# A change to a kernel

A Trainium2 kernel in Tile for eight cores. Each change is traced through the code before it is run; then its result is given, and at the end why.

## The inputs

From the reference program:

~~~python
kernel_name = 'mk_prb_d1_jaxref_r8_56cd9b'
~~~

The reference program's inputs, by name, type and shape, before any split over the cores:

~~~text
L0_attn_query: bfloat16 [16, 512, 128]
L0_attn_W_qkv: bfloat16 [384, 128]
L0_attn_b_qkv: bfloat16 [384]
L0_attn_W_out: bfloat16 [128, 128]
L0_attn_b_out: bfloat16 [128]
L0_attn_quantum_weights: bfloat16 [4, 8, 8]
L0_attn_photonic_phases: bfloat16 [16, 128]
L0_attn_entanglement_gates: bfloat16 [3, 8, 4]
L0_attn_superposition_logits: bfloat16 [4]
L0_ffn_Wg: bfloat16 [128, 8]
L0_ffn_W1: bfloat16 [8, 128, 512]
L0_ffn_b1: bfloat16 [8, 512]
L0_ffn_W2: bfloat16 [8, 512, 128]
L0_ffn_b2: bfloat16 [8, 128]
~~~

## The kernel

This version passes the check below.

~~~python
import math
import concourse.bass as bass
import concourse.tile as tile
from concourse import mybir
from concourse.libnrt import PhysicalAddress, get_dma_mask_from_physical, logical_to_physical_core_id
from concourse.masks import make_identity
F32 = mybir.dt.float32
BF16 = mybir.dt.bfloat16
U16 = mybir.dt.uint16
I32 = mybir.dt.int32
AF = mybir.ActivationFunctionType
OP = mybir.AluOpType
AX = mybir.AxisListType
PI = math.pi
def input_shard_spec():
    return {"L0_attn_query": (("core_a", "core_b", "hbm"), None, None)}
def kernel(tc: tile.TileContext, ins: dict, outs: list) -> None:
    nc = tc.nc
    v, s, g, t, sy = nc.vector, nc.scalar, nc.gpsimd, nc.tensor, nc.sync
    ins = {k: h[:] for k, h in ins.items()}
    x = ins["L0_attn_query"].flatten_outer_dims()
    out = outs[0][:].flatten_outer_dims()
    with (
        tc.tile_pool(name="con", bufs=1) as con,
        tc.tile_pool(name="wk", bufs=2) as wk,
        tc.tile_pool(name="hp", bufs=2, space=bass.MemoryType.PSUM) as hp,
        tc.tile_pool(name="fp", bufs=2, space=bass.MemoryType.PSUM) as fp,
        tc.tile_pool(name="ap", bufs=4, space=bass.MemoryType.PSUM) as ap,
    ):
        def C(shape, dt, name, tag=None):
            return con.tile(shape, dt, name=name, tag=tag or name)
        idf = C([128, 128], F32, "idf")
        make_identity(nc, idf[:])
        idb = C([128, 128], BF16, "idb")
        v.tensor_copy(idb[:], idf[:])
        xr = C([128, 8, 128], BF16, "xr")
        xv = x.rearrange("(r q) c -> r q c", q=8)
        for k in range(4):
            (sy if k % 2 == 0 else s).dma_start(out=xr[k * 32:k * 32 + 32], in_=xv[k * 32:k * 32 + 32])
        gt = C([128, 3, 8, 4], BF16, "gt")
        sy.dma_start(out=gt[:].rearrange("p a b c -> p (a b c)"),
                     in_=ins["L0_attn_entanglement_gates"].rearrange("a b c -> (a b c)").partition_broadcast(128))
        qwt = C([128, 4, 64], BF16, "qwt")
        sy.dma_start(out=qwt[:].rearrange("p a b -> p (a b)"),
                     in_=ins["L0_attn_quantum_weights"].rearrange("a b c -> (a b c)").partition_broadcast(128))
        ph = C([128, 1], BF16, "ph")
        pp = ins["L0_attn_photonic_phases"]
        sy.dma_start(out=ph[:], in_=bass.AP(pp.tensor, pp.offset, [[0, 8], [129, 16], [1, 1]]))
        wqkv = C([128, 3, 128], BF16, "wqkv")
        sy.dma_start(out=wqkv[:], in_=ins["L0_attn_W_qkv"].rearrange("(k p) c -> p k c", p=128))
        bq = C([1, 384], BF16, "bq")
        sy.dma_start(out=bq[:], in_=ins["L0_attn_b_qkv"].unsqueeze(0))
        wg16 = C([128, 8], BF16, "wg16")
        sy.dma_start(out=wg16[:], in_=ins["L0_ffn_Wg"])
        b1 = C([8, 512], BF16, "b1")
        sy.dma_start(out=b1[:], in_=ins["L0_ffn_b1"])
        b2 = C([64, 128], BF16, "b2")
        b2i = ins["L0_ffn_b2"]
        sy.dma_start(out=b2[:], in_=bass.AP(b2i.tensor, b2i.offset, [[128, 8], [0, 8], [1, 128]]))
        sl = C([128, 4], BF16, "sl")
        sy.dma_start(out=sl[:], in_=ins["L0_attn_superposition_logits"].partition_broadcast(128))
        wout = C([128, 128], BF16, "wout")
        sy.dma_start(out=wout[:], in_=ins["L0_attn_W_out"])
        bo = C([1, 128], BF16, "bo")
        sy.dma_start(out=bo[:], in_=ins["L0_attn_b_out"].unsqueeze(0))
        w1 = C([128, 8, 512], BF16, "w1")
        w1d = ins["L0_ffn_W1"].rearrange("e c h -> c e h")
        w2 = C([128, 8, 4, 128], BF16, "w2")
        w2d = ins["L0_ffn_W2"].rearrange("e (p b) c -> p e b c", b=4)
        for e in range(0, 8, 2):
            sy.dma_start(out=w1[:, e:e + 2, :], in_=w1d[:, e:e + 2, :])
            sy.dma_start(out=w2[:, e:e + 2], in_=w2d[:, e:e + 2])
        z0 = C([128, 1], F32, "z0")
        v.memset(z0[:], 0.0)
        z1 = C([128, 1], F32, "z1")
        s.activation(z1[:], z0[:], AF.Sqrt)
        eps = C([128, 1], F32, "eps")
        v.memset(eps[:], 1e-5)
        ones = C([1, 128], BF16, "ones")
        g.memset(ones[:], 1.0)
        qbd = C([128, 2, 4, 8, 128], BF16, "qbd")
        mg = C([128, 4], F32, "mg")
        v.tensor_reduce(out=mg[:], in_=idf[:].rearrange("p (a g d) -> p g a d", a=2, g=4), axis=AX.XY, op=OP.add)
        mq = C([128, 8], F32, "mq")
        v.tensor_reduce(out=mq[:], in_=idf[:].rearrange("p (h q j) -> p q h j", h=2, q=8), axis=AX.XY, op=OP.add)
        md = C([128, 8], F32, "md")
        v.tensor_reduce(out=md[:], in_=idf[:].rearrange("p (q d) -> p q d", q=8), axis=AX.X, op=OP.add)
        def rsqrt(dst, a, n, its=2):
            yy = wk.tile([128, n], F32, name="yy", tag="yy%d" % n, bufs=1)
            v.tensor_scalar(dst.bitcast(I32), a.bitcast(I32), 1, None, OP.logical_shift_right)
            v.tensor_scalar(dst.bitcast(I32), dst.bitcast(I32), -1.0, 1597463007.0, OP.mult, OP.add)
            for _ in range(its):
                v.tensor_tensor(yy[:], dst, dst, OP.mult)
                v.scalar_tensor_tensor(yy[:], yy[:], -0.5, a, OP.mult, OP.mult)
                v.scalar_tensor_tensor(dst, yy[:], 1.5, dst, OP.add, OP.mult)
        st = C([128, 8, 6], F32, "st")
        mv = C([128, 8, 2], F32, "mv")
        for b in range(8):
            v.bn_stats(st[:, b, :], xr[:, b, :])
        for b in range(8):
            v.bn_aggr(mv[:, b, :], st[:, b, :])
        rstd = C([128, 8], F32, "rstd")
        ve = C([128, 8], F32, "ve")
        s.activation(ve[:], mv[:, :, 1], AF.Sqrt, bias=eps[:])
        v.reciprocal(rstd[:], ve[:])
        nmr = C([128, 8], F32, "nmr")
        v.scalar_tensor_tensor(nmr[:], mv[:, :, 0], -1.0, rstd[:], OP.mult, OP.mult)
        xn = C([128, 8, 128], F32, "xn")
        for b in range(8):
            if b % 2 == 0:
                v.tensor_scalar(xn[:, b, :], xr[:, b, :], mv[:, b, 0:1], rstd[:, b:b + 1], OP.subtract, OP.mult)
            else:
                lni = s.activation(xn[:, b, :], xr[:, b, :], AF.Identity, bias=nmr[:, b:b + 1], scale=rstd[:, b:b + 1])
        wqkT = C([128, 256], BF16, "wqkT")
        wvT = C([128, 128], F32, "wvT")
        wps = ap.tile([128, 3, 128], BF16, name="wps", tag="a")
        for k in range(3):
            t.transpose(wps[:, k, :], wqkv[:, k, :], idb[:])
        s.copy(wqkT[:], wps[:, 0:2, :].rearrange("p a b -> p (a b)"))
        s.copy(wvT[:], wps[:, 2, :])
        wg = C([128, 8], F32, "wg")
        v.tensor_copy(wg[:], wg16[:])
        b1p = hp.tile([128, 4, 8], BF16, name="b1p", tag="h")
        b1r = b1[:].rearrange("e (p b) -> e b p", b=4)
        for hb in range(4):
            t.transpose(b1p[:, hb, :], b1r[:, hb, :], idb[0:8, 0:8])
        b1t = C([128, 4, 8], F32, "b1t")
        v.tensor_copy(b1t[:], b1p[:])
        mk = C([64, 8], F32, "mk")
        v.tensor_reduce(out=mk[:], in_=idf[0:64, 0:64].rearrange("p (e q) -> p q e", e=8), axis=AX.X, op=OP.add)
        xT32 = C([128, 1024], F32, "xT32")
        xT16 = C([128, 1024], BF16, "xT16")
        xg32 = xT32[:].rearrange("c (p g) -> c g p", g=8)
        xg16 = xT16[:].rearrange("c (p g) -> c g p", g=8)
        for hh in range(2):
            xp = ap.tile([128, 4, 128], F32, name="xp", tag="a")
            for b in range(4):
                t.transpose(xp[:, b, :], xn[:, hh * 4 + b, :], idf[:])
            xci = s.copy(xT16[:, hh * 512:hh * 512 + 512], xp[:].rearrange("p a b -> p (a b)"))
            v.tensor_copy(xT32[:, hh * 512:hh * 512 + 512], xp[:].rearrange("p a b -> p (a b)"))
        ang = C([128, 91], F32, "ang")
        phf = C([128, 1], F32, "phf")
        v.tensor_copy(phf[:], ph[:])
        hp2 = C([128, 3, 7], F32, "hp2")
        v.tensor_scalar_mul(hp2[:], gt[:, :, 0:7, 1], 0.5)
        ht2 = C([128, 3, 7], F32, "ht2")
        v.tensor_scalar_mul(ht2[:], gt[:, :, 0:7, 0], 0.5)
        dl = C([128, 2, 6], F32, "dl")
        v.tensor_tensor(dl[:], hp2[:, 0:2, 1:7], hp2[:, 1:3, 0:6], OP.subtract)
        for c in range(2):
            ph_c = -c * PI / 2
            v.tensor_scalar(ang[:, c * 7:c * 7 + 7], hp2[:, 0, :], -1.0, ph_c, OP.mult, OP.add)
            a7 = ang[:, 14:18].rearrange("p (k c) -> p k c", c=2)
            v.tensor_scalar(a7[:, :, c], hp2[:, 1:3, 6], -1.0, ph_c, OP.mult, OP.add)
            v.memset(ang[:, 18 + c:19 + c], ph_c)
            ad = ang[:, 20:44].rearrange("p (k c h) -> p k c h", k=2, c=2)
            v.tensor_scalar_add(ad[:, :, c, :], dl[:], ph_c)
            al = ang[:, 44:86].rearrange("p (c k i) -> p c k i", c=2, k=3)
            v.tensor_scalar_add(al[:, c], ht2[:], -(1 - 2 * c) * PI / 4)
        v.tensor_scalar(ang[:, 0:20], ang[:, 0:20], phf[:], None, OP.add)
        v.tensor_scalar_mul(ang[:, 86:87], phf[:], 2.0)
        v.tensor_scalar_add(ang[:, 87:91], qwt[:, :, 0], -PI / 2)
        rr = C([128, 91], F32, "rr")
        v.tensor_scalar_add(ang[:], ang[:], PI / 2)
        MG = 12582912.0
        v.tensor_scalar(rr[:], ang[:], 1.0 / (2 * PI), MG, OP.mult, OP.add)
        v.tensor_scalar_add(rr[:], rr[:], -MG)
        v.scalar_tensor_tensor(ang[:], rr[:], -2 * PI, ang[:], OP.mult, OP.add)
        PIF = 3.1415925
        v.tensor_scalar(ang[:], ang[:], PIF, -PIF, OP.min, OP.max)
        T = C([128, 91], F32, "T")
        with tc.issue_after(xci.ins):
            sin = s.activation(T[:], ang[:], AF.Sin)
        lam = C([128, 2, 3, 7], F32, "lam")
        v.tensor_scalar(lam[:].rearrange("p a b c -> p (a b c)"), T[:, 44:86], math.sqrt(2.0), -1.0, OP.mult, OP.add)
        le0 = C([128, 2, 7], F32, "le0")
        v.tensor_tensor(le0[:], lam[:, :, 0, :], T[:, 0:14].rearrange("p (c i) -> p c i", c=2), OP.mult)
        Td = T[:, 20:44].rearrange("p (k c h) -> p k c h", k=2, c=2)
        nsd = C([128, 2, 6], F32, "nsd")
        v.tensor_scalar_mul(nsd[:], Td[:, :, 1, :], -1.0)
        kap = C([128, 4], F32, "kap")
        v.tensor_tensor(kap[:], T[:, 87:91], T[:, 87:91], OP.mult)
        v.tensor_scalar(kap[:], kap[:], -0.0225, 0.0625, OP.mult, OP.add)
        dg = C([128, 2, 3, 6, 128], BF16, "dg", "D9")
        def diag(k):
            for h in range(6):
                g.tensor_scalar(dg[:, k, 0, h, :], idb[:], Td[:, k, 0, h:h + 1], 1.0, OP.mult, OP.mult)
                g.tensor_scalar(dg[:, k, 1, h, :], idb[:], Td[:, k, 1, h:h + 1], 1.0, OP.mult, OP.mult)
                g.tensor_scalar(dg[:, k, 2, h, :], idb[:], nsd[:, k, h:h + 1], 1.0, OP.mult, OP.mult)
        diag(0)
        diag(1)
        dg7 = C([128, 4, 128], BF16, "dg7")
        for j in range(4):
            g.tensor_scalar(dg7[:, j, :], idb[:], T[:, 14 + j:15 + j], 1.0, OP.mult, OP.mult)
        qk16 = C([128, 16, 8, 16], BF16, "qk16", "Q4")
        sq = C([128, 8, 256], F32, "sq", "S16")
        ss = C([128, 8, 16], F32, "ss")
        nr = C([128, 8, 16], F32, "nr")
        pjs = []
        for pr in range(4):
            pj = ap.tile([128, 2, 256], F32, name="pj", tag="a")
            pjs.append(pj)
            t.matmul(pj[:], ones[:], bq[:, 0:256].unsqueeze(1).to_broadcast([1, 2, 256]), start=True, stop=False)
            for bb in range(2):
                t.matmul(pj[:, bb, :], xg16[:, pr * 2 + bb], wqkT[:], start=False, stop=(bb == 1))
            s.activation(sq[:, pr * 2:pr * 2 + 2, :], pj[:], AF.Square)
            ssr = v.tensor_reduce(out=ss[:, pr * 2:pr * 2 + 2, :],
                            in_=sq[:, pr * 2:pr * 2 + 2, :].rearrange("p b (h d) -> p b h d", d=16), axis=AX.X, op=OP.add)
        tmp = C([128, 8, 1024], BF16, "tmp")
        gate, last = [sin], [sin]
        def experts():
            def second(n, e, hT):
                fo = fp.tile([128, 512], F32, name="fo", tag="f")
                for hb in range(4):
                    t.matmul(fo[:], w2[:, e, hb, :], hT[:, hb, :], start=(hb == 0), stop=(hb == 3))
                v.tensor_tensor(tmp[:, e, n * 512:n * 512 + 512], fo[:], cwB[:, e, n * 512:n * 512 + 512], OP.mult)
            prev = None
            for n in range(2):
                for e in range(8):
                    w1r = w1[:, e, :].rearrange("c (p b) -> c b p", b=4)
                    hT = wk.tile([128, 4, 512], BF16, name="hT", bufs=3)
                    with tc.issue_after(gate[0].ins):
                        for hb in range(4):
                            hps = hp.tile([128, 512], F32, name="hps", tag="h")
                            t.matmul(hps[:], w1r[:, hb, :], xT16[:, n * 512:n * 512 + 512], start=True, stop=True)
                            last[0] = s.activation(hT[:, hb, :], hps[:], AF.Gelu, bias=b1t[:, hb, e:e + 1])
                    if prev:
                        second(*prev)
                    prev = (n, e, hT)
                    yield
            second(*prev)
        ffn = experts()
        def pump(n=1):
            for _ in range(n):
                next(ffn, None)
        pump()
        gps = fp.tile([128, 8, 8], F32, name="gps", tag="f")
        for q in range(8):
            t.matmul(gps[:, q, :], xT32[:, q * 128:q * 128 + 128], wg[:], start=True, stop=True)
        vn = C([128, 8, 128], F32, "vn")
        sqv = C([128, 8, 128], F32, "sqv")
        ssv = C([128, 8, 8], F32, "ssv")
        nrv = C([128, 8, 8], F32, "nrv")
        for hh in range(2):
            pv = fp.tile([128, 4, 128], F32, name="pv", tag="f")
            t.matmul(pv[:], ones[:], bq[:, 256:384].unsqueeze(1).to_broadcast([1, 4, 128]), start=True, stop=False)
            for b in range(4):
                t.matmul(pv[:, b, :], xg32[:, hh * 4 + b], wvT[:], start=False, stop=(b == 3))
            s.copy(vn[:, hh * 4:hh * 4 + 4, :], pv[:])
            s.activation(sqv[:, hh * 4:hh * 4 + 4, :], pv[:], AF.Square)
        ssf = ss[:].rearrange("p a b -> p (a b)")
        v.tensor_scalar_max(ssf, ssf, 1e-24)
        rsqrt(nr[:].rearrange("p a b -> p (a b)"), ssf, 128)
        for pr in range(4):
            qkm = v.tensor_tensor(qk16[:, :, pr * 2:pr * 2 + 2, :].rearrange("p h b d -> p b h d"),
                            pjs[pr][:].rearrange("p b (h d) -> p b h d", d=16),
                            nr[:, pr * 2:pr * 2 + 2, :].unsqueeze(3).to_broadcast([128, 2, 16, 16]), OP.mult)
        with tc.issue_after(qkm.ins):
            gs = C([128, 8, 8], F32, "gs")
            v.tensor_copy(gs[:], gps[:])
            m1 = C([128, 8], F32, "m1")
            m2 = C([128, 8], F32, "m2")
            v.tensor_reduce(out=m1[:], in_=gs[:], axis=AX.X, op=OP.max)
            eq = C([128, 8, 8], F32, "eq")
            v.tensor_tensor(eq[:], gs[:], m1[:].unsqueeze(2).to_broadcast([128, 8, 8]), OP.is_equal)
            v.scalar_tensor_tensor(gs[:], eq[:], -1e30, gs[:], OP.mult, OP.add)
            v.tensor_reduce(out=m2[:], in_=gs[:], axis=AX.X, op=OP.max)
            eq2 = C([128, 8, 8], F32, "eq2")
            v.tensor_tensor(eq2[:], gs[:], m2[:].unsqueeze(2).to_broadcast([128, 8, 8]), OP.is_equal)
            v.tensor_tensor(m1[:], m1[:], m2[:], OP.subtract)
            s.activation(m1[:], m1[:], AF.Tanh, scale=0.5)
            v.tensor_scalar(m1[:], m1[:], 0.5, 0.5, OP.mult, OP.add)
            v.tensor_scalar(m2[:], m1[:], -1.0, 1.0, OP.mult, OP.add)
            cw = C([128, 8, 8], F32, "cw")
            cwq = cw[:].rearrange("p e q -> p q e")
            v.tensor_tensor(eq[:], eq[:], m1[:].unsqueeze(2).to_broadcast([128, 8, 8]), OP.mult)
            v.tensor_tensor(eq2[:], eq2[:], m2[:].unsqueeze(2).to_broadcast([128, 8, 8]), OP.mult)
            cwi = v.tensor_tensor(cwq, eq[:], eq2[:], OP.add)
            cwp = fp.tile([64, 128], F32, name="cwp", tag="f")
            t.transpose(cwp[:], cw[:].rearrange("p e q -> p (e q)"), idf[:])
            cwT = C([64, 128], BF16, "cwT")
            s.copy(cwT[:], cwp[:])
            cwd = tc.dram_tile([64, 128], BF16, name="cwd")
            sy.dma_start(out=cwd[:, :], in_=cwT[:])
            cwB = C([128, 8, 1024], BF16, "cwB", "S16")
            for e in range(0, 8, 2):
                sy.dma_start(out=cwB[:, e:e + 2].rearrange("p e m -> p (e m)"),
                             in_=cwd[e * 8:e * 8 + 16, :].rearrange("a b -> (a b)").partition_broadcast(128))
        with tc.issue_after(cwi.ins):
            for hh in range(2):
                v.tensor_reduce(out=ssv[:, hh * 4:hh * 4 + 4, :],
                                in_=sqv[:, hh * 4:hh * 4 + 4, :].rearrange("p b (h d) -> p b h d", d=16), axis=AX.X, op=OP.add)
            ssvf = ssv[:].rearrange("p a b -> p (a b)")
            v.tensor_scalar_max(ssvf, ssvf, 1e-24)
            rsqrt(nrv[:].rearrange("p a b -> p (a b)"), ssvf, 64)
        X = C([128, 8, 2, 128], BF16, "X", "xn")
        X2 = C([128, 7, 256], BF16, "X2")
        for hh in range(2):
            xp2 = ap.tile([128, 4, 2, 128], BF16, name="xp2", tag="a")
            for h4 in range(4):
                h = hh * 4 + h4
                for w in range(2):
                    t.transpose(xp2[:, h4, w, :], qk16[:, w * 8 + h].rearrange("p g d -> p (g d)"), idb[:])
            v.tensor_copy(X[:, hh * 4:hh * 4 + 4], xp2[:])
            n = 4 - hh
            s.activation(X2[:, hh * 4:hh * 4 + n, :], xp2[:, 0:n].rearrange("p a b c -> p a (b c)"), AF.Square)
        pump(2)
        Y3 = C([128, 2, 3, 8, 128], BF16, "Y3")
        Xf = X[:].rearrange("p h w q -> p h (w q)")
        groups = ((0, 4), (4, 7))
        def group_tiles(name, n):
            return [wk.tile([128, n, h1 - h0, 256], BF16, name="%s%d" % (name, gi), bufs=1) for gi, (h0, h1) in enumerate(groups)]
        F = group_tiles("F", 2)
        Y = wk.tile([128, 2, 7, 256], BF16, name="Y")
        for gi, (h0, h1) in enumerate(groups):
            for c in range(2):
                for i in range(h0, h1):
                    (v, g)[c].tensor_scalar(F[gi][:, c, i - h0, :], X2[:, i, :], le0[:, c, i:i + 1],
                                            T[:, c * 7 + i:c * 7 + i + 1], OP.mult, OP.add)
            for c in range(2):
                v.tensor_tensor(Y[:, c, h0:h1], F[gi][:, c], Xf[:, h0 + 1:h1 + 1, :], OP.mult)
        sg = C([128, 8, 16], F32, "sg")
        vs = C([128, 8, 8, 16], BF16, "vs")
        for k in range(2):
            S2 = group_tiles("S2", 2)
            ct = group_tiles("ct", 1)
            F = group_tiles("F", 2)
            for gi, (h0, h1) in enumerate(groups):
                s.activation(S2[gi][:].rearrange("p c h n -> p c (h n)"),
                             Y[:, :, h0:h1, :].rearrange("p c h n -> p c (h n)"), AF.Square)
                v.tensor_tensor(ct[gi][:, 0], S2[gi][:, 0], S2[gi][:, 1], OP.add)
                for c in range(2):
                    for i in range(h1 - h0):
                        fi = (v, g)[c].tensor_scalar(F[gi][:, c, i, :], ct[gi][:, 0, i, :],
                                                     lam[:, c, k + 1, h0 + i:h0 + i + 1], 1.0, OP.mult, OP.add)
            Yn = wk.tile([128, 2, 7, 256], BF16, name="Y") if k == 0 else None
            pump()
            for i0 in (0, 2, 4):
                gi, o = (0, i0) if i0 < 4 else (1, i0 - 4)
                for c in range(2):
                    z = ap.tile([128, 2, 256], F32, name="z", tag="a")
                    for ii in range(2):
                        h = i0 + ii
                        t.matmul(z[:, ii, :], dg[:, k, c, h, :], Y[:, 0, h + 1, :], start=True, stop=False)
                        t.matmul(z[:, ii, :], dg[:, k, 2 if c == 0 else 0, h, :], Y[:, 1, h + 1, :], start=False, stop=True)
                    if k == 0:
                        v.tensor_tensor(Yn[:, c, i0:i0 + 2, :], F[gi][:, c, o:o + 2, :], z[:], OP.mult)
                    else:
                        for w in range(2):
                            v.tensor_tensor(Y3[:, w, c, i0:i0 + 2, :], F[gi][:, c, o:o + 2, w * 128:w * 128 + 128],
                                            z[:, :, w * 128:w * 128 + 128], OP.mult)
            z = ap.tile([128, 2, 256], F32, name="z", tag="a")
            for c in range(2):
                zl = t.matmul(z[:, c, :], dg7[:, k * 2 + c, :], Xf[:, 7, :], start=True, stop=True)
            if k == 0:
                v.tensor_tensor(Yn[:, :, 6, :], F[1][:, :, 2, :], z[:], OP.mult)
            else:
                for w in range(2):
                    v.tensor_tensor(Y3[:, w, 0:2, 6, :], F[1][:, :, 2, w * 128:w * 128 + 128],
                                    z[:, :, w * 128:w * 128 + 128], OP.mult)
            Y = Yn
            with tc.issue_after(fi.ins):
                for hh in range(2):
                    b4 = slice(hh * 4, hh * 4 + 4)
                    if k == 0:
                        g.tensor_tensor(vn[:, b4].rearrange("p b (h d) -> p b h d", d=16),
                                        vn[:, b4].rearrange("p b (h d) -> p b h d", d=16),
                                        nrv[:, b4].unsqueeze(3).to_broadcast([128, 4, 8, 16]), OP.mult)
                        v.tensor_reduce(out=sg[:, b4], in_=vn[:, b4].rearrange("p b (h d) -> p b d h", d=16), axis=AX.X, op=OP.add)
                        v.tensor_scalar(sg[:, b4], sg[:, b4], 0.0, 2.0, OP.is_ge, OP.mult)
                        v.tensor_scalar_add(sg[:, b4], sg[:, b4], -1.0)
                    else:
                        g.tensor_tensor(vs[:, :, b4].rearrange("p h g d -> p g h d"),
                                        vn[:, b4].rearrange("p g (h d) -> p g h d", d=16),
                                        sg[:, b4].unsqueeze(2).to_broadcast([128, 4, 8, 16]), OP.mult)
            pump()
        for w in range(2):
            for c in range(2):
                v.tensor_scalar(Y3[:, w, c, 7, :], X[:, 7, w, :], T[:, 18 + c:19 + c], None, OP.mult)
        v.tensor_scalar_mul(Y3[:, 1, 2], Y3[:, 1, 0], -1.0)
        for g4 in range(4):
            if g4 == 3:
                g.tensor_scalar(qbd[:, :, g4], Y3[:, 0, 0:2], mg[:, g4:g4 + 1], 1.0, OP.mult, OP.mult)
            else:
                v.tensor_scalar(qbd[:, :, g4], Y3[:, 0, 0:2], mg[:, g4:g4 + 1], None, OP.mult)
        with tc.issue_after(zl.ins):
            VL = C([128, 8, 2, 8, 8], BF16, "VL")
            vp = ap.tile([128, 8, 128], BF16, name="vp", tag="a")
            for h in range(8):
                t.transpose(vp[:, h, :], vs[:, h].rearrange("p g d -> p (g d)"), idb[:])
            vpr = vp[:].rearrange("p j (q x hf) -> p hf x q j", q=8, hf=2)
            for hf in range(2):
                s.copy(VL[:, :, hf], vpr[:, hf])
        wor = C([128, 8, 128], BF16, "wor")
        wor8 = C([128, 8, 8, 16], BF16, "wor8")
        v.tensor_copy(wor8[:], wout[:].rearrange("o (i d) -> o i d", d=16).unsqueeze(2).to_broadcast([128, 8, 8, 16]))
        for hh in range(2):
            wops = ap.tile([128, 4, 128], F32, name="wops", tag="a")
            for i4 in range(4):
                i = hh * 4 + i4
                t.matmul(wops[:, i4, :], wor8[:, i].rearrange("o q d -> o (q d)"), idb[:], start=True, stop=True)
            v.tensor_scalar(wor[:, hh * 4:hh * 4 + 4], wops[:], T[:, 86:87], None, OP.mult)
        slm = C([128, 1], F32, "slm")
        v.tensor_reduce(out=slm[:], in_=sl[:], axis=AX.X, op=OP.max)
        sup = C([128, 4], F32, "sup")
        v.tensor_scalar(sup[:], sl[:], slm[:], None, OP.subtract)
        e6 = C([128, 4], F32, "e6")
        sm = C([128, 1], F32, "sm")
        e12 = C([128, 1], F32, "e12")
        v.memset(e12[:], 1e-12)
        def soft(sb, after):
            sqs = sqss[sb]
            A = wk.tile([128, 32, 8], F32, name="A", bufs=2)
            sqv = sqs[:].rearrange("p g a b c -> p (g a) b c")
            v.tensor_tensor(A[:], sqv[:, :, 0, :], sqv[:, :, 1, :], OP.add)
            mx = wk.tile([128, 32], F32, name="mx", bufs=2)
            v.tensor_reduce(out=mx[:], in_=A[:], axis=AX.X, op=OP.max)
            v.tensor_tensor(A[:], A[:], mx[:].unsqueeze(2).to_broadcast([128, 32, 8]), OP.subtract)
            E_ = wk.tile([128, 4, 32, 8], F32, name="E_", tag="Y")
            Z = wk.tile([128, 128], F32, name="Z", bufs=2)
            with tc.issue_after(after.ins):
                for c in range(4):
                    ei = s.activation(E_[:, c], A[:], AF.Exp, scale=kap[:, c:c + 1])
            Ev = E_[:].rearrange("p c n j -> p (c n) j")
            v.tensor_reduce(out=Z[:], in_=Ev, axis=AX.X, op=OP.add)
            v.reciprocal(Z[:], Z[:])
            evi = v.tensor_tensor(Ev, Ev, Z[:].unsqueeze(2).to_broadcast([128, 128, 8]), OP.mult)
            if sb == 0:
                with tc.issue_after(ei.ins):
                    ei = s.activation(sup[:], sup[:], AF.Exp)
                    with tc.issue_after(evi.ins):
                        v.tensor_reduce(out=sm[:], in_=sup[:], axis=AX.X, op=OP.add)
                        v.reciprocal(sm[:], sm[:])
                        v.tensor_scalar(sup[:], sup[:], sm[:], None, OP.mult)
                        v.tensor_scalar_mul(e6[:], sup[:], 1e-6)
            return Ev, ei
        def root(Ev, after):
            w16 = wk.tile([128, 4, 2, 128], BF16, name="w16", bufs=2)
            with tc.issue_after(after.ins):
                r = s.activation(w16[:].rearrange("p a b c -> p (a b c)"), Ev.rearrange("p a b -> p (a b)"), AF.Sqrt, bias=e12[:])
            w16s.append(w16)
            return r
        K3 = Y3[:, 1]
        sqss, w16s = [], []
        for sb in range(2):
            sqs = C([128, 2, 16, 2, 8], F32, "sqs%d" % sb, ("X2", "sqv")[sb])
            sqss.append(sqs)
            sps = [ap.tile([128, 16, 16], F32, name="sp%d" % gh, tag="a") for gh in range(2)]
            for col in range(16):
                if sb == 0 and col % 8 == 4:
                    pump()
                if sb == 1 and col == 4:
                    pump()
                hf, q = col // 8, col % 8
                for cc in range(2):
                    for tt in range(4):
                        p = q * 16 + sb * 8 + tt * 2 + hf
                        for gh in range(2):
                            lo = gh * 64
                            sl_ = t.matmul(sps[gh][tt * 32:tt * 32 + 32, col, :],
                                     qbd[lo:lo + 64, cc, :, :, p].rearrange("p a b -> p (a b)"),
                                     K3[lo:lo + 64, cc:cc + 2, :, p], start=(cc == 0), stop=(cc == 1))
            for gh in range(2):
                sqa = s.activation(sqs[:, gh].rearrange("p a b c -> p (a b c)"), sps[gh][:].rearrange("p a b -> p (a b)"), AF.Square)
            if sb == 0:
                Ev0, gate[0] = soft(0, sqa)
            else:
                r0 = root(Ev0, last[0])
                Ev1, ei = soft(1, r0)
                gate[0] = root(Ev1, ei)
            if sb == 0:
                with tc.issue_after(sl_.ins):
                    VT = C([128, 8, 128], BF16, "VT", "Q4")
                    vp2 = ap.tile([128, 8, 128], BF16, name="vp2", tag="a")
                    for k in range(8):
                        t.transpose(vp2[:, k, :], VL[:, k].rearrange("p a b c -> p (a b c)"), idb[:])
                    v.tensor_copy(VT[:], vp2[:])
                    Vb = C([128, 64, 8, 16], BF16, "Vb")
                    for q in range(8):
                        g.tensor_scalar(Vb[:, :, q, :], VT[:].rearrange("p a (b d) -> p (a b) d", d=16), mq[:, q:q + 1], 1.0,
                                        OP.mult, OP.mult)
        wob = C([128, 8, 8, 128], BF16, "wob", "qbd")
        for q in range(8):
            g.tensor_scalar(wob[:, :, q, :], wor[:], md[:, q:q + 1], 1.0, OP.mult, OP.mult)
        b2x = C([64, 8, 128], BF16, "b2x")
        for q in range(8):
            g.tensor_scalar(b2x[:, q], b2[:], mk[:, q:q + 1], 1.0, OP.mult, OP.mult)
        am = C([128, 4, 2, 512], BF16, "am", "D9")
        for sb in range(2):
            w16 = w16s[sb]
            wT = C([128, 4, 2, 128], BF16, "wT%d" % sb, ("xn", "vn")[sb])
            wp = ap.tile([128, 4, 2, 128], BF16, name="wp", tag="a")
            for c in range(4):
                for gh in range(2):
                    t.transpose(wp[:, c, gh, :], w16[:, c, gh, :], idb[:])
                v.tensor_scalar(wT[:, c], wp[:, c], sup[:, c:c + 1], None, OP.mult)
            Wb = wk.tile([128, 4, 4, 2, 64], BF16, name="Wb", tag=("F0", "S20")[sb], bufs=1)
            for th in range(2):
                wvs = [ap.tile([128, 4, 2, 8, 8], F32, name="wv%d" % hf, tag="a") for hf in range(2)]
                for t2 in range(2):
                    for gg in range(8):
                        for hf in range(2):
                            lo = hf * 64
                            tt = th * 2 + t2
                            o = tt * 32 + (gg % 4) * 8
                            t.matmul(wvs[hf][:, :, t2, gg, :],
                                     Vb[lo:lo + 64, (sb * 4 + tt) * 8 + gg].rearrange("p a b -> p (a b)"),
                                     wT[lo:lo + 64, :, gg // 4, o:o + 8], start=True, stop=True)
                for hf in range(2):
                    s.copy(Wb[:, :, th * 2:th * 2 + 2, hf, :], wvs[hf][:].rearrange("p c t g i -> p c t (g i)"))
            Wi = Wb[:].rearrange("p c t f u -> p c (t f u)").bitcast(U16)
            amb = am[:, :, sb]
            ami = amb.bitcast(U16)
            v.tensor_scalar(ami, Wi, 0x7FFF, None, OP.bitwise_and)
            v.tensor_scalar(Wi, Wi, 0x8000, None, OP.bitwise_and)
            for c in range(4):
                v.tensor_scalar(amb[:, c], amb[:, c], e6[:, c:c + 1], sup[:, c:c + 1], OP.max, OP.min)
            v.tensor_tensor(ami, ami, Wi, OP.bitwise_or)
            v.tensor_tensor(amb[:, 0:2], amb[:, 0:2], amb[:, 2:4], OP.add)
            v.tensor_tensor(amb[:, 0], amb[:, 0], amb[:, 1], OP.add)
        for _ in ffn:
            pass
        outr = out.rearrange("(k r q) c -> r k q c", k=8, q=8)
        yo = [C([128, 512], BF16, "yo%d" % n) for n in range(2)]
        ev = [C([128, 8, 512], BF16, "ev%d" % n, ("Vb", "Y3")[n]) for n in range(2)]
        with tc.collective(replica_groups=[list(range(8))], shared_outs=[e_[:] for e_ in ev], sems=2) as cc:
            yps = [ap.tile([128, 4, 128], F32, name="yp", tag="a") for n in range(2)]
            def add(n, es):
                for e in es:
                    for q4 in range(4):
                        m = (n * 4 + q4) * 128
                        t.matmul(yps[n][:, q4, :], tmp[:, e, m:m + 128], idb[:], start=False, stop=False)
            for n in range(2):
                t.matmul(yps[n][:], ones[:], bo[:].unsqueeze(1).to_broadcast([1, 4, 128]), start=True, stop=False)
                t.matmul(yps[n][:], cwT[:], b2x[:, n * 4:n * 4 + 4], start=False, stop=False)
                t.matmul(yps[n][:], idb[:], xr[:, n * 4:n * 4 + 4, :], start=False, stop=False)
                add(n, range(8 - n))
            ms = am[:, 0].rearrange("p s (r i) -> p (s r) i", i=8)
            for n in range(2):
                if n == 1:
                    add(1, [7])
                for i in range(8):
                    t.matmul(yps[n][:], ms[:, :, i], wob[:, i, n * 4:n * 4 + 4, :], start=False, stop=(i == 7))
                v.tensor_copy(yo[n][:], yps[n][:].rearrange("p q c -> p (q c)"))
            for arm in tc.SwitchCoreId([mybir.EngineType.Pool, mybir.EngineType.SP]):
                rank = arm.logical % 8
                root = PhysicalAddress.from_phys(logical_to_physical_core_id(arm.logical - rank, arm.node_id_4) % 128,
                                                 node_id=arm.node_id_4)
                for n in range(2):
                    cc.remote_dma(ev[n][:, rank, :], yo[n][:], remote_sem=cc.sems[n], pid=root.pnc, routing_id=root.rid,
                                  dma_engine_mask=get_dma_mask_from_physical(arm.pa.phys, root.phys))
                if rank == 0:
                    for n in range(2):
                        peers = [PhysicalAddress.from_phys(logical_to_physical_core_id(arm.logical + r, arm.node_id_4) % 128,
                                                           node_id=arm.node_id_4) for r in range(8)]
                        inc = sum(get_dma_mask_from_physical(p.phys, root.phys).bit_count() for p in peers)
                        cc.wait_inc(cc.sems[n], inc, acquire=[ev[n][:]])
                        sy.dma_start(out=outr[:, :, n * 4:n * 4 + 4, :], in_=ev[n][:].rearrange("r k (q c) -> r k q c", q=4))
~~~

## The check

Each version is built for the chip and then run in the instruction-level simulator with its race detector on. The run must end, and the outputs must be finite and agree with the reference within bounds. A version can fail by a data race, a semaphore race, a deadlock, NaN or inf, wrong values, a read of memory that it has not written, or a refusal by the build. The simulator fills memory that was never written with NaN and refuses most reads of bytes that still belong to an earlier tile. Tile gives a tile its slot at its first write; tiles of one tag take their slots in the order in which the code first writes them, while other ready work may be reordered; a deadlock over slots is found when the kernel is built.

## Change 1, to the kernel above

~~~diff
--- before.py
+++ after.py
@@ -181,17 +181,30 @@
         kap = C([128, 4], F32, "kap")
         v.tensor_tensor(kap[:], T[:, 87:91], T[:, 87:91], OP.mult)
         v.tensor_scalar(kap[:], kap[:], -0.0225, 0.0625, OP.mult, OP.add)
-        dg = C([128, 2, 3, 6, 128], BF16, "dg", "D9")
-        def diag(k):
-            for h in range(6):
-                g.tensor_scalar(dg[:, k, 0, h, :], idb[:], Td[:, k, 0, h:h + 1], 1.0, OP.mult, OP.mult)
-                g.tensor_scalar(dg[:, k, 1, h, :], idb[:], Td[:, k, 1, h:h + 1], 1.0, OP.mult, OP.mult)
-                g.tensor_scalar(dg[:, k, 2, h, :], idb[:], nsd[:, k, h:h + 1], 1.0, OP.mult, OP.mult)
-        diag(0)
-        diag(1)
-        dg7 = C([128, 4, 128], BF16, "dg7")
-        for j in range(4):
-            g.tensor_scalar(dg7[:, j, :], idb[:], T[:, 14 + j:15 + j], 1.0, OP.mult, OP.mult)
+        dr = C([128, 41, 128], BF16, "dr", "D9")
+        dg = dr[:, 0:20]
+        for h in range(6):
+            for j, col in enumerate((Td[:, 0, 0, h:h + 1], Td[:, 0, 1, h:h + 1], nsd[:, 0, h:h + 1])):
+                g.tensor_scalar(dg[:, j * 6 + h, :], idb[:], col, 1.0, OP.mult, OP.mult)
+        for c in range(2):
+            g.tensor_scalar(dg[:, 18 + c, :], idb[:], T[:, 14 + c:15 + c], 1.0, OP.mult, OP.mult)
+        P2 = C([128, 2, 64], BF16, "P2")
+        for c in range(2):
+            v.tensor_tensor(P2[:, c], idb[:, 0:64], idb[:, 64:128], OP.add)
+        cf = C([128, 21, 2], F32, "cf")
+        v.tensor_copy(cf[:, 0:6, :].rearrange("p h c -> p c h"), Td[:, 1])
+        v.tensor_copy(cf[:, 6:12, 0], nsd[:, 1])
+        v.tensor_copy(cf[:, 6:12, 1], Td[:, 1, 0])
+        v.tensor_copy(cf[:, 12:14, :], T[:, 16:20].rearrange("p (k c) -> p k c", c=2))
+        v.tensor_copy(cf[:, 14:21, :].rearrange("p h c -> p c h"), lam[:, :, 2, :])
+        rt = dr[:, 20:41]
+        rt4 = rt.rearrange("p m (c x) -> p m c x", c=2)
+        for eng, m0, m1 in ((v, 12, 21), (g, 0, 12)):
+            eng.tensor_tensor(rt4[:, m0:m1], P2[:].unsqueeze(1).to_broadcast([128, m1 - m0, 2, 64]),
+                              cf[:, m0:m1, :].unsqueeze(3).to_broadcast([128, m1 - m0, 2, 64]), OP.mult)
+        swp = C([128, 128], BF16, "swp")
+        v.tensor_copy(swp[:, 0:64], idb[:, 64:128])
+        v.tensor_scalar_mul(swp[:, 64:128], idb[:, 0:64], -1.0)
         qk16 = C([128, 16, 8, 16], BF16, "qk16", "Q4")
         sq = C([128, 8, 256], F32, "sq", "S16")
         ss = C([128, 8, 16], F32, "ss")
@@ -305,7 +318,7 @@
             n = 4 - hh
             s.activation(X2[:, hh * 4:hh * 4 + n, :], xp2[:, 0:n].rearrange("p a b c -> p a (b c)"), AF.Square)
         pump(2)
-        Y3 = C([128, 2, 3, 8, 128], BF16, "Y3")
+        Y3 = C([128, 3, 2, 8, 128], BF16, "Y3")
         Xf = X[:].rearrange("p h w q -> p h (w q)")
         groups = ((0, 4), (4, 7))
         def group_tiles(name, n):
@@ -315,7 +328,7 @@
         for gi, (h0, h1) in enumerate(groups):
             for c in range(2):
                 for i in range(h0, h1):
-                    (v, g)[c].tensor_scalar(F[gi][:, c, i - h0, :], X2[:, i, :], le0[:, c, i:i + 1],
+                    fi = (v, g)[c].tensor_scalar(F[gi][:, c, i - h0, :], X2[:, i, :], le0[:, c, i:i + 1],
                                             T[:, c * 7 + i:c * 7 + i + 1], OP.mult, OP.add)
             for c in range(2):
                 v.tensor_tensor(Y[:, c, h0:h1], F[gi][:, c], Xf[:, h0 + 1:h1 + 1, :], OP.mult)
@@ -323,41 +336,66 @@
         vs = C([128, 8, 8, 16], BF16, "vs")
         for k in range(2):
             S2 = group_tiles("S2", 2)
-            ct = group_tiles("ct", 1)
             F = group_tiles("F", 2)
-            for gi, (h0, h1) in enumerate(groups):
-                s.activation(S2[gi][:].rearrange("p c h n -> p c (h n)"),
+            if k == 0:
+                ct = group_tiles("ct", 1)
+            for gi, h0, h1 in ((0, 0, 2), (0, 2, 4), (1, 4, 7)):
+                o = gi * 4
+                s.activation(S2[gi][:, :, h0 - o:h1 - o, :].rearrange("p c h n -> p c (h n)"),
                              Y[:, :, h0:h1, :].rearrange("p c h n -> p c (h n)"), AF.Square)
-                v.tensor_tensor(ct[gi][:, 0], S2[gi][:, 0], S2[gi][:, 1], OP.add)
-                for c in range(2):
-                    for i in range(h1 - h0):
-                        fi = (v, g)[c].tensor_scalar(F[gi][:, c, i, :], ct[gi][:, 0, i, :],
-                                                     lam[:, c, k + 1, h0 + i:h0 + i + 1], 1.0, OP.mult, OP.add)
+                if k == 0:
+                    v.tensor_tensor(ct[gi][:, 0, h0 - o:h1 - o], S2[gi][:, 0, h0 - o:h1 - o], S2[gi][:, 1, h0 - o:h1 - o], OP.add)
+                    for c in range(2):
+                        for i in range(h0, h1):
+                            fi = (v, g)[c].tensor_scalar(F[gi][:, c, i - o, :], ct[gi][:, 0, i - o, :],
+                                                         lam[:, c, 1, i:i + 1], 1.0, OP.mult, OP.add)
             Yn = wk.tile([128, 2, 7, 256], BF16, name="Y") if k == 0 else None
+            if k == 1:
+                z = ap.tile([128, 2, 256], F32, name="z", tag="a")
+                for gh in range(2):
+                    t.matmul(z[:, gh, :], rt[gh * 64:gh * 64 + 64, 13, :], Xf[gh * 64:gh * 64 + 64, 7, :], start=True, stop=True)
+                s.copy(Y3[:, 0:2, :, 7, :].rearrange("p w g q -> p g w q"), z[:].rearrange("p g (w q) -> p g w q", w=2))
             pump()
-            for i0 in (0, 2, 4):
-                gi, o = (0, i0) if i0 < 4 else (1, i0 - 4)
-                for c in range(2):
-                    z = ap.tile([128, 2, 256], F32, name="z", tag="a")
-                    for ii in range(2):
-                        h = i0 + ii
-                        t.matmul(z[:, ii, :], dg[:, k, c, h, :], Y[:, 0, h + 1, :], start=True, stop=False)
-                        t.matmul(z[:, ii, :], dg[:, k, 2 if c == 0 else 0, h, :], Y[:, 1, h + 1, :], start=False, stop=True)
+            for h in range(7):
+                gi, o = h // 4, h % 4
+                z = ap.tile([128, 2, 256], F32, name="z", tag="a")
+                for b in range(2):
                     if k == 0:
-                        v.tensor_tensor(Yn[:, c, i0:i0 + 2, :], F[gi][:, c, o:o + 2, :], z[:], OP.mult)
+                        if h == 6:
+                            t.matmul(z[:, b, :], dg[:, 18 + b, :], Xf[:, 7, :], start=True, stop=True)
+                        else:
+                            t.matmul(z[:, b, :], dg[:, b * 6 + h, :], Y[:, 0, h + 1, :], start=True, stop=False)
+                            t.matmul(z[:, b, :], dg[:, (12, 0)[b] + h, :], Y[:, 1, h + 1, :], start=False, stop=True)
                     else:
-                        for w in range(2):
-                            v.tensor_tensor(Y3[:, w, c, i0:i0 + 2, :], F[gi][:, c, o:o + 2, w * 128:w * 128 + 128],
-                                            z[:, :, w * 128:w * 128 + 128], OP.mult)
-            z = ap.tile([128, 2, 256], F32, name="z", tag="a")
-            for c in range(2):
-                zl = t.matmul(z[:, c, :], dg7[:, k * 2 + c, :], Xf[:, 7, :], start=True, stop=True)
-            if k == 0:
-                v.tensor_tensor(Yn[:, :, 6, :], F[1][:, :, 2, :], z[:], OP.mult)
-            else:
-                for w in range(2):
-                    v.tensor_tensor(Y3[:, w, 0:2, 6, :], F[1][:, :, 2, w * 128:w * 128 + 128],
-                                    z[:, :, w * 128:w * 128 + 128], OP.mult)
+                        lo = slice(b * 64, b * 64 + 64)
+                        if h == 6:
+                            t.matmul(z[:, b, :], rt[lo, 12, :], Xf[lo, 7, :], start=True, stop=True)
+                        else:
+                            t.matmul(z[:, b, :], rt[lo, h, :], Y[lo, 0, h + 1, :], start=True, stop=False)
+                            t.matmul(z[:, b, :], rt[lo, 6 + h, :], Y[lo, 1, h + 1, :], start=False, stop=True)
+                if k == 0:
+                    v.tensor_tensor(Yn[:, :, h, :], F[gi][:, :, o, :], z[:], OP.mult)
+                else:
+                    u = ap.tile([128, 2, 256], F32, name="u", tag="a")
+                    for b in range(2):
+                        lo = slice(b * 64, b * 64 + 64)
+                        for c in range(2):
+                            zl = t.matmul(u[:, b, :], rt[lo, 14 + h, :], S2[gi][lo, c, o, :], start=(c == 0), stop=(c == 1))
+                    s.activation(F[gi][:, :, o, :], u[:], AF.Copy, bias=1.0)
+                    v.tensor_tensor(Y3[:, 0:2, :, h, :].rearrange("p w g q -> p g w q"),
+                                    F[gi][:, :, o, :].rearrange("p g (w q) -> p g w q", w=2),
+                                    z[:].rearrange("p g (w q) -> p g w q", w=2), OP.mult)
+                    if h in (3, 6):
+                        hs = slice(0, 4) if h == 3 else slice(4, 8)
+                        for gh in range(2):
+                            kp = ap.tile([128, 512], F32, name="kp", tag="a")
+                            t.matmul(kp[:], swp[:], Y3[:, 1, gh, hs, :], start=True, stop=True)
+                            s.copy(Y3[:, 2, gh, hs, :], kp[:].rearrange("p (h q) -> p h q", h=4))
+                        for g4 in (3, 0, 1, 2):
+                            if g4 == 3:
+                                g.tensor_scalar(qbd[:, :, g4, hs], Y3[:, 0, :, hs, :], mg[:, g4:g4 + 1], 1.0, OP.mult, OP.mult)
+                            else:
+                                v.tensor_scalar(qbd[:, :, g4, hs], Y3[:, 0, :, hs, :], mg[:, g4:g4 + 1], None, OP.mult)
             Y = Yn
             with tc.issue_after(fi.ins):
                 for hh in range(2):
@@ -374,15 +412,6 @@
                                         vn[:, b4].rearrange("p g (h d) -> p g h d", d=16),
                                         sg[:, b4].unsqueeze(2).to_broadcast([128, 4, 8, 16]), OP.mult)
             pump()
-        for w in range(2):
-            for c in range(2):
-                v.tensor_scalar(Y3[:, w, c, 7, :], X[:, 7, w, :], T[:, 18 + c:19 + c], None, OP.mult)
-        v.tensor_scalar_mul(Y3[:, 1, 2], Y3[:, 1, 0], -1.0)
-        for g4 in range(4):
-            if g4 == 3:
-                g.tensor_scalar(qbd[:, :, g4], Y3[:, 0, 0:2], mg[:, g4:g4 + 1], 1.0, OP.mult, OP.mult)
-            else:
-                v.tensor_scalar(qbd[:, :, g4], Y3[:, 0, 0:2], mg[:, g4:g4 + 1], None, OP.mult)
         with tc.issue_after(zl.ins):
             VL = C([128, 8, 2, 8, 8], BF16, "VL")
             vp = ap.tile([128, 8, 128], BF16, name="vp", tag="a")
@@ -440,7 +469,6 @@
                 r = s.activation(w16[:].rearrange("p a b c -> p (a b c)"), Ev.rearrange("p a b -> p (a b)"), AF.Sqrt, bias=e12[:])
             w16s.append(w16)
             return r
-        K3 = Y3[:, 1]
         sqss, w16s = [], []
         for sb in range(2):
             sqs = C([128, 2, 16, 2, 8], F32, "sqs%d" % sb, ("X2", "sqv")[sb])
@@ -452,14 +480,11 @@
                 if sb == 1 and col == 4:
                     pump()
                 hf, q = col // 8, col % 8
-                for cc in range(2):
+                for gh in range(2):
                     for tt in range(4):
                         p = q * 16 + sb * 8 + tt * 2 + hf
-                        for gh in range(2):
-                            lo = gh * 64
-                            sl_ = t.matmul(sps[gh][tt * 32:tt * 32 + 32, col, :],
-                                     qbd[lo:lo + 64, cc, :, :, p].rearrange("p a b -> p (a b)"),
-                                     K3[lo:lo + 64, cc:cc + 2, :, p], start=(cc == 0), stop=(cc == 1))
+                        sl_ = t.matmul(sps[gh][tt * 32:tt * 32 + 32, col, :], qbd[:, gh, :, :, p].rearrange("p a b -> p (a b)"),
+                                       Y3[:, 1:3, gh, :, p], start=True, stop=True)
             for gh in range(2):
                 sqa = s.activation(sqs[:, gh].rearrange("p a b c -> p (a b c)"), sps[gh][:].rearrange("p a b -> p (a b)"), AF.Square)
             if sb == 0:
~~~

### Trace

1. Hunks in order.
 - Constants: `dg` and `dg7` give way to `dr` [128,41,128] BF16 (tag D9, 10496 B per partition against 9216 B). `P2`, `cf`, `swp` are new.
 - `Y3` becomes [128,3,2,8,128], the same bytes. `fi` is also set in the first F loop.
 - Polynomial loop: squares go in three pieces, `ct` exists only for k=0, and there is one `z` per h. For k=1, K=64 matmuls from `rt` fill `z` and `u` (pool `ap`, tag "a", 4 banks), `s.activation(..., AF.Copy, bias=1.0)` makes F, and `kp` plus the `qbd` writes move inside.
 - The old Y3 row-7, negate and qbd block is removed, and so is `K3`.
 - Score matmuls become one K=128 matmul per (gh, tt), `start=True, stop=True`.

2. Space. D9 grows by 1280 B, `dg7` frees 1024 B, and P2 (256), cf (168) and swp (256) are added. That is under 1 KiB net. PSUM stays at hp 2 + fp 2 + ap 4 = 8 banks; `z`, `u` and `kp` are each 2048 B, one bank.

3. Constant contents. `dg[:, j * 6 + h, :]` fills rows 0..17 and `dg[:, 18 + c, :]` fills 18 and 19 from T[14:16], the old `dg7` for k=0. `P2[p,c,x]` is 1 where p%64 = x. cf rows 0..5 hold Td[:,1,c], rows 6..11 hold (nsd, Td[:,1,0]), rows 12 and 13 hold T[16:18] and T[18:20], and rows 14..20 hold lam[:,c,2,i]. All 21 rows are written before `rt4`. The v piece covers m 12..20 and the g piece 0..11, so all 21 matrices exist. The operands are SBUF only, which suits GpSimd.

4. Are the k=0 values kept? For h=0, b=0: dg[0] on Y[:,0,1] plus dg[12] on Y[:,1,1]; b=1: dg[6] and dg[0]. These are the old pairs (0,2) and (1,0). For h=5: dg[5], dg[17]; dg[11], dg[5]. For h=6: dg[18+b] on Xf row 7. F index: h=3 gives (0,3), h=4 gives (1,0), h=6 gives (1,2), inside [4] and [3]. Kept.

5. Are the k=1 values kept? `rt[lo, h, :]` is [64,128], so output row c*64+x gets cf[b*64+x,h,c]·Y[b*64+x]. The sum with rt[6+h] gives real rows cos·Y0 − sin·Y1 and imaginary rows sin·Y0 + cos·Y1. `u` gives lam·(S2_0+S2_1), and F = 1+u. Row 7 uses cf[13], the old T[18:20]. So Y3 now has partition (c,x) and index [w, gh, h, q].

6. Scores. `swp` as lhsT sends rows 64..127 to 0..63, and minus rows 0..63 to 64..127, so Y3[:,2] = (k_im, −k_re). The K=128 sum gives q_re·k_re + q_im·k_im, then q_re·k_im − q_im·k_re, the old two-step sum. `mg` depends on p%64//16, so the mask fits the new partitions. Row 7 is written before the h=6 kp read of hs 4:8, and hs 0:4 is complete at h=3. No unwritten read here.

7. Slots. At k=1, S2 waits on the k=0 `ct` adds and F on the k=0 Yn products, all earlier in the code. For each h, z is first written, then u. u's reader is the F activation and z's reader is the Y3 product, and neither needs a tag "a" tile later than u. kp needs Y3 from finished products. `am` (D9) follows every matmul on `dr`. `fi` at k=1 is the k=0 Pool instruction, already traced. No cycle appears.

8. PSUM banks of the new K=64 matmuls. First trip at k=1:
`t.matmul(z[:, gh, :], rt[gh * 64:gh * 64 + 64, 13, :], Xf[gh * 64:gh * 64 + 64, 7, :], start=True, stop=True)`.
gh=0 uses partitions 0..63, array rows 0..63, and writes z[:,0,:], bytes 0..1023 of the bank on 128 partitions. gh=1 uses rows 64..127 and writes z[:,1,:], bytes 1024..2047 of the same bank, all four quadrants. Can these run together? The row groups are disjoint. The Trainium skill (TensorE page) states that matmuls on distinct row groups run concurrently, starting about 4 ns apart, while N=256 columns take over 100 ns. Finishing in program order does not stop that overlap.

9. Does anything separate them? Both are TensorE instructions on one queue, with no instruction of another engine between that the second must wait for. The Tile rules give two TensorE instructions in a bank queue order only, and except row tiles from what that covers. The Trainium skill (PSUM page) says two TensorE writes from different row tiles of one tiling mode into one bank and quadrant collide, with error at four or more fp32 columns. Here there are 256. Disjoint columns do not help, because the bank is the unit.

10. The same at h=0: `rt[lo, h, :]` then `rt[lo, 6 + h, :]` for b=0 on rows 0..63 into z[:,0], then b=1 on rows 64..127 into z[:,1], same bank. The last b=0 matmul and the first b=1 matmul are neighbours. `u[:, b, :]` repeats it with rt[14+h], through h=6. So there is one crossing in the row-7 tile and two for each of seven h.

11. Is this pattern already in the kernel elsewhere? The old score loop used lo = gh*64 with `sps[gh]`, a tile per row half, and `wvs[hf]` does the same with `Vb[lo:lo + 64`. The `yps` and `pj` chains mix K=1, 64 and 128, but all start at row 0, so their row groups overlap. The shared z and u banks are new with this change.

12. Remaining places. The new score matmuls use all 128 rows into column tiles tt*32, so no two row tiles are involved. `kp` is K=128. Copy with bias 1.0 reads PSUM and writes SBUF, which ScalarE may do. Removed writes of Y3 and qbd are replaced in steps 5 and 6.

13. Weighing: arithmetic, space and slots close. The fault that stands is two row tiles writing one PSUM bank with nothing between them, first in the row-7 `z` at k=1 and then in every `z` and `u`; it lies in the code on every schedule that keeps the pair adjacent. The forecast is a PSUM bank conflict, counted as a data race. What remains open is whether the detector sees the two matmuls overlap.

Verdict before the run: it fails with a data race (chance of passing: 14 in 100).

### Result

The version failed with a data race.

~~~text
concourse.bass_interp.WorkerRaceCondition: Worker process crashed during simulation: 1 (exit code 1), 2 (exit code 1), 3 (exit code 1), 4 (exit code 1), 5 (exit code 1), 6 (exit code 1), 7 (exit code 1), 8 (exit code 1)
Worker 1 raised bass_rust.PsumBankConflict: PSUM bank conflict (core 0): PE WRITE(z_645) and the earlier PE WRITE(z_645) both use PSUM bank 4, partitions 0-31, and nothing orders them: the earlier instruction is PE instruction #239 and engine PE is only synchronized with PE instructions through #209. PSUM collision: two Tensor Engine matmuls from different row tiles (stationary operands at SBUF partitions 0 and 64, tiling mode 64x128) write the same PSUM bank quadrant (partitions 0-127 and 0-127) without ordering. The PE array runs different row tiles of one tiling mode concurrently; on trn2 t [cut]
Prior Instruction I-646 :  PE Matmult wait:S[DVE_88]>=144 out=[dt.float32@z_645_set:[[512, 128], [1, 256]]] in=[dt.bfloat16@X_439_set+1792:[[2048, 64], [1, 256]], dt.bfloat16@dr_275_set+4224:[[5248, 64], [1, 128]]] start_tensor_calc=True stop_tensor_calc=True tile_size=(64, 128) tile_position=(0, 0) ldweights=False  layer=timed_kernel
Current Instruction I-647 :  PE Matmult out=[dt.float32@z_645_set+256:[[512, 128], [1, 256]]] in=[dt.bfloat16@X_439_set+132864:[[2048, 64], [1, 256]], dt.bfloat16@dr_275_set+340096:[[5248, 64], [1, 128]]] start_tensor_calc=True stop_tensor_calc=True tile_size=(64, 128) tile_position=(64, 0) ldweights=False  update:S[PE_88]+=2 layer=timed_kernel
Prior Instruction Traceback:
File "kernel.py", line 356, in kernel
t.matmul(z[:, gh, :], rt[gh * 64:gh * 64 + 64, 13, :], Xf[gh * 64:gh * 64 + 64, 7, :], start=True, stop=True)
~~~

## Trying a fix

Step 8 found this fault. I-646 and I-647 are the `gh` = 0 and 1 matmuls of the row-7 `z`: stationary starts 0 and 64, bank 4, PE instruction #239 unordered. Steps 10 and 11 give the others, every `z` and `u` at k=1; each row half needs its own bank.

~~~diff
--- before.py
+++ after.py
@@ -352,13 +352,14 @@
             Yn = wk.tile([128, 2, 7, 256], BF16, name="Y") if k == 0 else None
             if k == 1:
-                z = ap.tile([128, 2, 256], F32, name="z", tag="a")
                 for gh in range(2):
-                    t.matmul(z[:, gh, :], rt[gh * 64:gh * 64 + 64, 13, :], Xf[gh * 64:gh * 64 + 64, 7, :], start=True, stop=True)
-                s.copy(Y3[:, 0:2, :, 7, :].rearrange("p w g q -> p g w q"), z[:].rearrange("p g (w q) -> p g w q", w=2))
+                    z = ap.tile([128, 256], F32, name="z", tag="a")
+                    t.matmul(z[:], rt[gh * 64:gh * 64 + 64, 13, :], Xf[gh * 64:gh * 64 + 64, 7, :], start=True, stop=True)
+                    s.copy(Y3[:, 0:2, gh, 7, :], z[:].rearrange("p (w q) -> p w q", w=2))
             pump()
             for h in range(7):
                 gi, o = h // 4, h % 4
-                z = ap.tile([128, 2, 256], F32, name="z", tag="a")
                 for b in range(2):
+                    if b == 0 or k == 1:
+                        z = ap.tile([128, 2, 256], F32, name="z", tag="a")
                     if k == 0:
                         if h == 6:
@@ -370,20 +371,16 @@
                         lo = slice(b * 64, b * 64 + 64)
                         if h == 6:
-                            t.matmul(z[:, b, :], rt[lo, 12, :], Xf[lo, 7, :], start=True, stop=True)
+                            t.matmul(z[:, 0, :], rt[lo, 12, :], Xf[lo, 7, :], start=True, stop=True)
                         else:
-                            t.matmul(z[:, b, :], rt[lo, h, :], Y[lo, 0, h + 1, :], start=True, stop=False)
-                            t.matmul(z[:, b, :], rt[lo, 6 + h, :], Y[lo, 1, h + 1, :], start=False, stop=True)
+                            t.matmul(z[:, 0, :], rt[lo, h, :], Y[lo, 0, h + 1, :], start=True, stop=False)
+                            t.matmul(z[:, 0, :], rt[lo, 6 + h, :], Y[lo, 1, h + 1, :], start=False, stop=True)
+                        for c in range(2):
+                            zl = t.matmul(z[:, 1, :], rt[lo, 14 + h, :], S2[gi][lo, c, o, :], start=(c == 0), stop=(c == 1))
+                        s.activation(F[gi][:, b, o, :], z[:, 1, :], AF.Copy, bias=1.0)
+                        v.tensor_tensor(Y3[:, 0:2, b, h, :], F[gi][:, b, o, :].rearrange("p (w q) -> p w q", w=2),
+                                        z[:, 0, :].rearrange("p (w q) -> p w q", w=2), OP.mult)
                 if k == 0:
                     v.tensor_tensor(Yn[:, :, h, :], F[gi][:, :, o, :], z[:], OP.mult)
                 else:
-                    u = ap.tile([128, 2, 256], F32, name="u", tag="a")
-                    for b in range(2):
-                        lo = slice(b * 64, b * 64 + 64)
-                        for c in range(2):
-                            zl = t.matmul(u[:, b, :], rt[lo, 14 + h, :], S2[gi][lo, c, o, :], start=(c == 0), stop=(c == 1))
-                    s.activation(F[gi][:, :, o, :], u[:], AF.Copy, bias=1.0)
-                    v.tensor_tensor(Y3[:, 0:2, :, h, :].rearrange("p w g q -> p g w q"),
-                                    F[gi][:, :, o, :].rearrange("p g (w q) -> p g w q", w=2),
-                                    z[:].rearrange("p g (w q) -> p g w q", w=2), OP.mult)
                     if h in (3, 6):
                         hs = slice(0, 4) if h == 3 else slice(4, 8)
~~~

At k=1 each bank is written from one row half only: the z sum in columns 0..255, then the lam sum beside it. Reuse waits for the readers. Two tiles per h still rotate through four slots, and the F read orders ScalarE before VectorE. The second start clears bits, not the finished sum. The main remaining risk is a value bound, since lam is now rounded to BF16, or a fault that the first one hid. Chance of passing: 82 in 100.

The patched version passed the check.

The run shows that the conflict is gone and that the check finds no second fault behind it; the patched version was not run on a chip. The patch cures the fault. It gives up the single `F` activation and single `Y3` product per h, now two each. In the forecast, "each bank is written from one row half only" holds per tile: the banks of tag "a" rotate between both halves, and reuse waits for readers.

## Why change 1 failed

The Trainium skill's PSUM page decides it: two TensorE writes from different row tiles of one tiling mode into one bank and quadrant need ordering between them. Before the change the `z` matmuls used all 128 rows, so there was only one row tile. The old score loop, which did split the rows, gave each half its own `sps[gh]`.

A chip would be harmed: the PSUM page measured error 1004 for this pairing at four or more fp32 columns.

The trace in hindsight. Steps 8 and 9 decided it and hold. The result settles the doubt left in step 13, whether the detector sees the overlap: it reports the pair because nothing orders the two writes, at the first such pair. Step 10's "one crossing in the row-7 tile and two for each of seven h" is right as the count of 0-to-64 crossings: 15 in all. The pass of the patched version bears out steps 5 and 6 on values and scores, as far as the check reaches. It does not test the slot order of `z` and then `u` in step 7, because the patch replaced it.

To carry over. When matmuls are split into row tiles, here K=64 halves at partitions 0 and 64, check that no two row tiles of one tiling mode write one PSUM bank and quadrant without something that orders them. Giving each row tile its own PSUM tile does this while both tiles are live; separate columns of one bank do not.
